# Normalising the first head group's attention output during the second group's projection, with inverse sums broadcast by DMA

A Trainium2 kernel in raw Bass, reviewed for correctness before it was run.

## The reference

~~~python
import numpy as np
import jax
import jax.numpy as jnp
def _softmax(x, axis=-1):
    return jax.nn.softmax(x, axis=axis)
def _gelu(x):
    return jax.nn.gelu(x, approximate=True)
def _silu(x):
    return jax.nn.silu(x)
def _sigmoid(x):
    return jax.nn.sigmoid(x)
def _layernorm(x, axis=-1, eps=1e-5):
    m = jnp.mean(x, axis=axis, keepdims=True)
    v = jnp.var(x, axis=axis, keepdims=True)
    return (x - m) / jnp.sqrt(v + eps)
def _scatter_add(tgt, idx, src, axis=0):
    return tgt.at[idx].add(src)
def _segment_sum(src, seg, n):
    return jax.ops.segment_sum(src, seg, n)
kernel_name = 'mk_conv_seq_d2_conv_nchw256_17440b'
def setup_inputs(seed: int = 0):
    np.random.seed(seed)
    _w = jnp.asarray
    def _rec_inputs():
        import jax
        import jax.numpy as jnp
        _gk = jax.random.key(seed)
        x = -0.0005207 + 1.001 * jax.random.normal(jax.random.fold_in(_gk, 1), (2, 256, 64, 64), jnp.float32)
        return x
    x = _rec_inputs()
    def _L0_conv_setup():
        import jax, jax.numpy as jnp
        import numpy as np
        B, C, H, W = (2, 256, 64, 64)
        NUM_HEADS = 8
        key = jax.random.key(seed)
        k1, k2, k3 = jax.random.split(key, 3)
        x = jax.random.normal(k1, (B, C, H, W), dtype=jnp.float32)
        w_qkv = jax.random.normal(k2, (3 * C, C), dtype=jnp.float32) * (1.0 / np.sqrt(C))
        w_proj = jax.random.normal(k3, (C, C), dtype=jnp.float32) * (1.0 / np.sqrt(C))
        return {'x': x, 'w_qkv': w_qkv, 'w_proj': w_proj}
    _L0_conv_all = _L0_conv_setup()
    _L0_conv_in = {k: v for k, v in _L0_conv_all.items() if k in ('w_qkv', 'w_proj', )}
    del _L0_conv_all
    def _L1_conv_setup():
        import jax, jax.numpy as jnp
        import numpy as np
        B, C, H, W = (8, 256, 64, 64)
        CM = C // 4
        CI = C - CM
        EPS = 1e-05
        def _conv1x1(t, w, b):
            return jnp.einsum('bchw,oc->bohw', t, w) + b[None, :, None, None]
        def _maxpool2(t):
            b, c, h, w = t.shape
            return t.reshape(b, c, h // 2, 2, w // 2, 2).max(axis=(3, 5))
        key = jax.random.key(seed)
        ks = jax.random.split(key, 12)
        return {'x': jax.random.normal(ks[0], (B, C, H, W), dtype=jnp.float32), 'g_w': jax.random.normal(ks[1], (C, C), dtype=jnp.float32) * 0.05, 'g_b': jax.random.normal(ks[2], (C,), dtype=jnp.float32) * 0.01, 'theta_w': jax.random.normal(ks[3], (CM, CM), dtype=jnp.float32) * 0.1, 'theta_b': jax.random.normal(ks[4], (CM,), dtype=jnp.float32) * 0.01, 'phi_w': jax.random.normal(ks[5], (CM, CI), dtype=jnp.float32) * 0.06, 'phi_b': jax.random.normal(ks[6], (CM,), dtype=jnp.float32) * 0.01, 'W_w': jax.random.normal(ks[7], (C, C), dtype=jnp.float32) * 0.05, 'W_b': jax.random.normal(ks[8], (C,), dtype=jnp.float32) * 0.01, 'bn_gamma': jax.random.normal(ks[9], (C,), dtype=jnp.float32) * 0.1 + 1.0, 'bn_beta': jax.random.normal(ks[10], (C,), dtype=jnp.float32) * 0.01, 'bn_mean': jax.random.normal(ks[11], (C,), dtype=jnp.float32) * 0.1, 'bn_var': jnp.ones((C,), dtype=jnp.float32)}
    _L1_conv_all = _L1_conv_setup()
    _L1_conv_in = {k: v for k, v in _L1_conv_all.items() if k in ('g_w', 'g_b', 'theta_w', 'theta_b', 'phi_w', 'phi_b', 'W_w', 'W_b', 'bn_gamma', 'bn_beta', 'bn_mean', 'bn_var', )}
    del _L1_conv_all
    return {
        "x": x,
        "L0_conv_w_qkv": _L0_conv_in["w_qkv"],
        "L0_conv_w_proj": _L0_conv_in["w_proj"],
        "L1_conv_g_w": _L1_conv_in["g_w"],
        "L1_conv_g_b": _L1_conv_in["g_b"],
        "L1_conv_theta_w": _L1_conv_in["theta_w"],
        "L1_conv_theta_b": _L1_conv_in["theta_b"],
        "L1_conv_phi_w": _L1_conv_in["phi_w"],
        "L1_conv_phi_b": _L1_conv_in["phi_b"],
        "L1_conv_W_w": _L1_conv_in["W_w"],
        "L1_conv_W_b": _L1_conv_in["W_b"],
        "L1_conv_bn_gamma": _L1_conv_in["bn_gamma"],
        "L1_conv_bn_beta": _L1_conv_in["bn_beta"],
        "L1_conv_bn_mean": _L1_conv_in["bn_mean"],
        "L1_conv_bn_var": _L1_conv_in["bn_var"],
    }
def reference(x, L0_conv_w_qkv, L0_conv_w_proj, L1_conv_g_w, L1_conv_g_b, L1_conv_theta_w, L1_conv_theta_b, L1_conv_phi_w, L1_conv_phi_b, L1_conv_W_w, L1_conv_W_b, L1_conv_bn_gamma, L1_conv_bn_beta, L1_conv_bn_mean, L1_conv_bn_var):
    import jax
    import jax.numpy as jnp
    def _L0_conv_ref(x, w_qkv, w_proj):
        import jax, jax.numpy as jnp
        import numpy as np
        B, C, H, W = (2, 256, 64, 64)
        NUM_HEADS = 8
        b, c, h, w = x.shape
        hd = NUM_HEADS
        d = c // hd
        n = h * w
        qkv = jnp.einsum('oc,bchw->bohw', w_qkv, x)
        q, k, v = jnp.split(qkv, 3, axis=1)
        def reshape(t):
            return t.reshape(b, hd, d, n)
        q, k, v = map(reshape, (q, k, v))
        scores = jnp.einsum('bhdi,bhdj->bhij', q, k) / jnp.sqrt(jnp.asarray(d, x.dtype))
        attn = jax.nn.softmax(scores, axis=-1)
        out = jnp.einsum('bhij,bhdj->bhdi', attn, v)
        out = out.reshape(b, c, h, w)
        return jnp.einsum('oc,bchw->bohw', w_proj, out) + x
    def _L1_conv_ref(x, g_w, g_b, theta_w, theta_b, phi_w, phi_b, W_w, W_b, bn_gamma, bn_beta, bn_mean, bn_var):
        import jax, jax.numpy as jnp
        import numpy as np
        B, C, H, W = (8, 256, 64, 64)
        CM = C // 4
        CI = C - CM
        EPS = 1e-05
        def _conv1x1(t, w, b):
            return jnp.einsum('bchw,oc->bohw', t, w) + b[None, :, None, None]
        def _maxpool2(t):
            b, c, h, w = t.shape
            return t.reshape(b, c, h // 2, 2, w // 2, 2).max(axis=(3, 5))
        b, c, h, w = x.shape
        ci = c // 4
        mask_ch = x[:, :ci]
        img_ch = x[:, ci:]
        g_x = _maxpool2(_conv1x1(x, g_w, g_b)).reshape(b, c, -1).transpose(0, 2, 1)
        theta_x = _conv1x1(mask_ch, theta_w, theta_b).reshape(b, ci, -1).transpose(0, 2, 1)
        phi_x = _maxpool2(_conv1x1(img_ch, phi_w, phi_b)).reshape(b, ci, -1)
        f = jnp.einsum('bnc,bcm->bnm', theta_x, phi_x)
        f_div_C = jax.nn.softmax(f, axis=-1)
        y = jnp.einsum('bnm,bmc->bnc', f_div_C, g_x)
        y = y.transpose(0, 2, 1).reshape(b, c, h, w)
        W_y = _conv1x1(y, W_w, W_b)
        inv = jax.lax.rsqrt(bn_var + EPS)
        W_y = (W_y - bn_mean[None, :, None, None]) * (inv * bn_gamma)[None, :, None, None] + bn_beta[None, :, None, None]
        return W_y + x
    def _gn(v, G=32, eps=1e-5):
        B_, C_, H_, W_ = v.shape
        g = v.reshape(B_, G, C_ // G, H_, W_)
        m = jnp.mean(g, axis=(2, 3, 4), keepdims=True)
        s = jnp.var(g, axis=(2, 3, 4), keepdims=True)
        return ((g - m) / jnp.sqrt(s + eps)).reshape(v.shape)
    def _ln_c(v, eps=1e-6):
        m = jnp.mean(v, axis=1, keepdims=True)
        s = jnp.var(v, axis=1, keepdims=True)
        return (v - m) / jnp.sqrt(s + eps)
    def _ln_t(v, eps=1e-5):
        m = jnp.mean(v, axis=-1, keepdims=True)
        s = jnp.var(v, axis=-1, keepdims=True)
        return (v - m) / jnp.sqrt(s + eps)
    def _to_tokens(v):
        B_, C_, H_, W_ = v.shape
        return v.reshape(B_, C_, H_ * W_).transpose(0, 2, 1)
    def _from_tokens(t, like):
        B_, C_, H_, W_ = like.shape
        return t.transpose(0, 2, 1).reshape(B_, C_, H_, W_)
    x = _L0_conv_ref(x, L0_conv_w_qkv, L0_conv_w_proj)
    x = _L1_conv_ref(x, L1_conv_g_w, L1_conv_g_b, L1_conv_theta_w, L1_conv_theta_b, L1_conv_phi_w, L1_conv_phi_b, L1_conv_W_w, L1_conv_W_b, L1_conv_bn_gamma, L1_conv_bn_beta, L1_conv_bn_mean, L1_conv_bn_var)
    return x
_drawn_inputs = setup_inputs
def setup_inputs(seed=0):
    import zlib
    import numpy as np
    out = dict(_drawn_inputs(seed))
    spreads = {'L1_conv_bn_var': (1.0, 0.2)}
    factors = {'L1_conv_g_b': 8.0,
     'L1_conv_theta_b': 8.0,
     'L1_conv_phi_b': 8.0,
     'L1_conv_W_b': 7.242,
     'L1_conv_bn_beta': 6.689}
    for name, (base, spread) in spreads.items():
        noise = np.random.default_rng([zlib.crc32(name.encode()), seed]).standard_normal(out[name].shape)
        drawn = base * np.exp(spread * noise) if base else spread * noise
        out[name] = jnp.asarray(drawn.astype(out[name].dtype))
    for name, factor in factors.items():
        out[name] = (out[name] * factor).astype(out[name].dtype)
    return out
~~~

## The kernel before

This version passed the check below.

Parts that the change does not touch are left out, as marked.

~~~python
from collections import namedtuple
from contextlib import ExitStack
import concourse.bass as bass
from concourse import mybir
ALU = mybir.AluOpType
ACT = mybir.ActivationFunctionType
AX = mybir.AxisListType
F32 = mybir.dt.float32
F16 = mybir.dt.float16
BF16 = mybir.dt.bfloat16
I32 = mybir.dt.int32
B, C, H, W = 2, 256, 64, 64
N = H * W
CT = C // 128
HEADS, D = 8, 32
G = 4
NG = HEADS // G
CH = 512
NC = N // CH
JT = N // 128
CM = C // 4
M = N // 4
MT = M // 128
LP = G * CH // 128
EPS = 1e-5
QS = 16.0
MW = 1024.0
MW1 = 256.0
SCORE1 = 1.0 / (QS * QS)
PS = 1024.0
WS = 256.0
YS = 1.0 / (QS * WS)
LIMIT = 60.0
SCORE = 1.0 / (QS * QS * float(D) ** 0.5)
RING = 8
LAG = 2
SUM_D = [2, 6, 9, 13, 16, 20, 23, 27]
SUM_V = [j for j in range(JT) if j not in SUM_D]
ADDS = len(SUM_V) - 1
PV_FROM = 2
PV_MORE = [8, 14, 20, 26]
def adds_through(j):
    return max(1, sum(1 for t in SUM_V if t <= j) - 1)
def halves_by(i):
    return sum(3 if k in PV_MORE else 2 for k in range(PV_FROM, i + 1))
TERMS = [(0, 0), (0, 1), (1, 0)]
SIDES = [("g", c, k) for c in range(NC) for k in range(CT)] + [("gt", m, 0) for m in range(MT)]
SIDES.insert(16, ("turn", 0, 0))
TURNED = SIDES.index(("turn", 0, 0))
FIRST = 3
SIDES_AT = [[] for _ in range(JT)]
for _s in range(FIRST, len(SIDES)):
    SIDES_AT[(_s - FIRST) * (JT - 1) // (len(SIDES) - FIRST)].append(_s)
assert SUM_V[:2] == [0, 1] and halves_by(JT - 1) == 2 * JT and JT % RING == 0
Part = namedtuple("Part", "tensor tensor_end scalar vector vector_end gpsimd sync sems signals")
KB = 1024
def conv_seq(nc, x, wqkv, wproj, gw, tw, pw, ww, vectors, biases, out, r_dram, r1_dram):
    x_v = x.rearrange("b (t p) n -> b p t n", p=128)
    out_v = out.rearrange("b (t p) n -> b p t n", p=128)
    with ExitStack() as root:
# ... lines 61 to 64 left out
        def sb(ctx, name, shape, dt=F32):
            return ctx.enter_context(nc.sbuf_tensor(unique(name), shape, dt))
        def sem(ctx, name):
            return ctx.enter_context(nc.semaphore(unique(name)))
        scores6 = root.enter_context(nc.psum_tensor("scores6", [128, 6 * CH], F32))
        bank = [scores6[:, i * 3 * CH:(i + 1) * 3 * CH] for i in range(2)]
        psOL = root.enter_context(nc.psum_tensor("psOL", [128, 2 * CH], F32))
        psO, psL = psOL[:, 0:CH], psOL[:, CH:2 * CH]
        def slot(i):
            return scores6[:, (i % 6) * CH:(i % 6 + 1) * CH]
        wq = [sb(root, f"wq_{n}", [128, CT, 3 * C], F16) for n in ("hi", "lo")]
# ... lines 76 to 83 left out
        X = sb(root, "X", [128, CT, N])
        O = sb(root, "O", [128, CT, N])
# ... lines 86 to 88 left out
        L = sb(root, "L", [128, CH])
# ... lines 90 to 97 left out
        RING_AT = 48 * KB
        LATE = 82 * KB
        Q = view(0, (1, 2, N), F16)[:, 0]
        K = view(16 * KB, (1, 2, N), F16)[:, 0]
        V = view(32 * KB, (1, JT, G * D))[:, 0]
        QK = view(0, (2, 2, N), F16)
        Xh = view(RING_AT, (1, CT, N), F16)[:, 0]
        Xl = view(RING_AT + 16 * KB, (1, CT, N), F16)[:, 0]
        sq = [view(80 * KB + 2 * KB * k, (1, 2, CH), BF16)[:, 0] for k in range(2)]
        most = view(84 * KB, (1, 2, CH), BF16)[:, 0]
        top = view(86 * KB, (1, 1, CH), BF16)[:, 0, 0]
        P = view(RING_AT, (1, RING * G, CH))[:, 0]
        acc = view(RING_AT + 64 * KB, (1, G, CH))[:, 0]
        accD = view(RING_AT + 72 * KB, (1, G, CH))[:, 0]
        wq32 = view(RING_AT + 40 * KB, (1, CT, 3 * C))[:, 0]
        cw32 = view(RING_AT + 48 * KB, (1, CT, CM + CM + C))[:, 0]
        tw_sb, pw_sb, gw_sb = cw32[:, 0, 0:CM], cw32[:, :, CM:2 * CM], cw32[:, :, 2 * CM:]
        s_wq = sem(root, "s_wq")
        s_wqs = sem(root, "s_wqs")
        s_w = sem(root, "s_w")
# ... lines 118 to 133 left out
        LOADED = 16 * (len(loads) + len(small))
        SPREAD = 2 + 16 * 2 * G
        once = [s_wq, s_wqs, s_w, s_zero, s_sp, s_id, s_hd, s_cw, s_sq0, s_bn, s_clean, s_past] + s_x
        def load_x(sp, b, c):
            cs = slice(c * CH, (c + 1) * CH)
            sp.dma_start(X[:, :, cs], x_v[b, :, :, cs]).then_inc(s_x[c], 16)
        def end_phase(sems):
            with nc.Block() as block:
                @block.gpsimd
# ... lines 143 to 161 left out
        def sync_setup(sp):
# ... lines 163 to 173 left out
            for r in range(2 * G):
                g, h = divmod(r, G)
                sp.dma_start(spread[32 * g + h:32 * g + h + 1, h * D:(h + 1) * D], ones[0:1, :]).then_inc(s_sp, 16)
        def gpsimd_setup(pool):
            nc.gpsimd.memset(ident[:], 0.0).then_inc(s_id, 1)
# ... lines 179 to 181 left out
        def vector_setup(dve):
            nc.vector.memset(cw32[:, :, 0:CM], 0.0).then_inc(s_zero, 1)
            nc.vector.memset(pw_sb[:, 0, :], 0.0).then_inc(s_zero, 1)
            nc.vector.memset(ones[:], 1.0).then_inc(s_sp, 1)
            nc.vector.memset(spread[:], 0.0).then_inc(s_sp, 1)
            nc.vector.memset(heads[:], 0.0).then_inc(s_hd, 1)
            dve.wait_ge(s_hd, 1)
# ... lines 189 to 192 left out
            nc.vector.scalar_tensor_tensor(out=wq[1][:], in0=wq32, scalar=WS, in1=wq[0][:],
                                           op0=ALU.mult, op1=ALU.subtract).then_inc(s_wqs, 1)
        def scalar_setup(act):
            act.wait_ge(s_wq, 16)
# ... lines 197 to 203 left out
        def vector_weights(dve):
            dve.wait_ge(s_w, LOADED)
            nc.vector.tensor_scalar(sA[:, :, 0], col[:, :, 5], EPS, None, ALU.add).then_inc(s_bn, 1)
            dve.wait_ge(s_bn, 1)
            nc.vector.reciprocal(sA[:, :, 1], sA[:, :, 0]).then_inc(s_bn, 1)
            dve.wait_ge(s_cw, 1)
            nc.vector.scalar_tensor_tensor(out=cw[1][:], in0=cw32, scalar=WS, in1=cw[0][:],
                                           op0=ALU.mult, op1=ALU.subtract).then_inc(s_cw, 1)
        def vector_deviation(dve):
            dve.wait_ge(s_sq0, 1)
            nc.vector.tensor_tensor(sA[:, :, 1], sA[:, :, 0], col[:, :, 2], ALU.mult).then_inc(s_bn, 1)
            nc.vector.tensor_tensor(col[:, :, 6], col[:, :, 1], col[:, :, 4], ALU.subtract).then_inc(s_bn, 1)
            dve.wait_ge(s_bn, 4)
            nc.vector.tensor_tensor(col[:, :, 7], col[:, :, 6], sA[:, :, 1], ALU.mult).then_inc(s_bn, 1)
            dve.wait_ge(s_bn, 5)
            nc.vector.tensor_tensor(sA[:, :, 2], col[:, :, 7], col[:, :, 3], ALU.add).then_inc(s_bn, 1)
            nc.vector.tensor_scalar(sA[:, :, 3], sA[:, :, 1], 1.0 / (PS * QS), None, ALU.mult).then_inc(s_bn, 1)
            dve.wait_ge(s_bn, 7)
        def projection(g):
            s_mm = sem(root, f"s_mm_{g}")
            s_ev = sem(root, f"s_ev_{g}")
            s_hi = sem(root, f"s_hi_{g}")
            s_xh = sem(root, f"s_xh_{g}")
            s_xl = sem(root, f"s_xl_{g}")
            s_sq = sem(root, f"s_sqr_{g}")
            s_nx = sem(root, f"s_nx_{g}")
            s_vm = sem(root, f"s_vm_{g}")
            s_ve = sem(root, f"s_ve_{g}")
            def both_units(c):
                return scores6[:, 3 * c % 6 * CH:(3 * c % 6 + 2) * CH].rearrange("p (k n) -> p k n", n=CH)
            def tensor(pe, between):
                def unit(c, k):
                    w = 3 * c + k
                    if w >= 6:
                        pe.wait_ge(s_ev, c - 1)
                    outs = slice(k * C + g * 128, k * C + (g + 1) * 128)
                    for n, (wp, xp) in enumerate(((0, Xh), (1, Xh), (0, Xl))):
                        if n == 0:
                            pe.wait_ge(s_xh, c + 1)
                        if n == 2:
                            pe.wait_ge(s_xl, c + 1)
                        for t in range(CT):
                            last = nc.tensor.matmul(slot(w), wq[wp][:, t, outs], xp[:, t, c * CH:(c + 1) * CH],
                                                    start=(n == 0 and t == 0), stop=(n == 2 and t == CT - 1))
                    last.then_inc(s_mm, 1)
                def value_unit(c):
                    if c >= 2:
                        pe.wait_ge(s_ve, c - 1)
                    for r in range(4):
                        js = slice((4 * c + r) * 128, (4 * c + r + 1) * 128)
                        for t in range(CT):
                            for n, (xp, wp) in enumerate(((Xh, 0), (Xh, 1), (Xl, 0))):
                                last = nc.tensor.matmul(
                                    slot(3 * c + 2)[:, r * 128:(r + 1) * 128], xp[:, t, js],
                                    wq[wp][:, t, 2 * C + g * 128:2 * C + (g + 1) * 128],
                                    start=(t == 0 and n == 0), stop=(t == CT - 1 and n == 2))
                    last.then_inc(s_vm, 1)
                for c in range(NC):
                    unit(c, 0)
# ... lines 263 to 266 left out
            def scalar(act, loaded, room, q_free):
                def high(c):
                    cs = slice(c * CH, (c + 1) * CH)
                    if loaded:
                        act.wait_ge(s_x[c], loaded)
                    nc.scalar.activation(Xh[:, :, cs], X[:, :, cs], ACT.Copy, scale=QS).then_inc(s_xh, 1)
                if room:
                    room(act)
                high(0)
                for c in range(NC):
                    cs = slice(c * CH, (c + 1) * CH)
                    if c + 1 < NC:
                        high(c + 1)
                    act.wait_ge(s_mm, 2 * c + 2)
                    if c == 0 and q_free:
                        act.wait_ge(*q_free)
                    nc.scalar.activation(QK[:, :, 0, cs], both_units(c), ACT.Copy, scale=1.0 / WS).then_inc(s_hi, 1)
                    if c >= 2:
                        act.wait_ge(s_nx, max(1, c - 2))
                    act.wait_ge(s_hi, c + 1)
                    nc.scalar.activation(sq[c % 2], QK[:, :, 0, cs], ACT.Square).then_inc(s_sq, 1)
                    act.wait_ge(s_vm, c + 1)
                    nc.scalar.activation(V[:, 4 * c:4 * c + 4, :].rearrange("p j n -> p (j n)"), slot(3 * c + 2),
                                         ACT.Copy, scale=1.0 / (QS * WS)).then_inc(s_ve, 1)
            def vector(dve, between):
                def largest(c):
                    dve.wait_ge(s_sq, c + 1)
                    if c >= 2:
                        dve.wait_ge(s_nx, c - 1)
                    nc.vector.tensor_tensor(most, most if c >= 2 else sq[0], sq[c % 2], ALU.max).then_inc(s_nx, 1)
                def low(c):
                    cs = slice(c * CH, (c + 1) * CH)
                    dve.wait_ge(s_xh, c + 1)
                    nc.vector.scalar_tensor_tensor(out=Xl[:, :, cs], in0=X[:, :, cs], scalar=QS, in1=Xh[:, :, cs],
                                                   op0=ALU.mult, op1=ALU.subtract).then_inc(s_xl, 1)
                low(0)
                if between:
                    between(dve)
                for c in range(NC):
                    cs = slice(c * CH, (c + 1) * CH)
                    if c + 1 < NC:
                        low(c + 1)
                    dve.wait_ge(s_hi, c + 1)
                    nc.vector.scalar_tensor_tensor(out=QK[:, :, 1, cs], in0=both_units(c), scalar=1.0 / WS,
                                                   in1=QK[:, :, 0, cs], op0=ALU.mult, op1=ALU.subtract
                                                   ).then_inc(s_ev, 1)
                    if c >= 2:
                        largest(c - 1)
                largest(NC - 1)
                dve.wait_ge(s_nx, NC - 1)
                nc.vector.tensor_tensor(top, most[:, 0, :], most[:, 1, :], ALU.max).then_inc(s_nx, 1)
            sems = [s_mm, s_ev, s_hi, s_xh, s_xl, s_sq, s_nx, s_vm, s_ve]
            signals = dict(ev=s_ev, ve=s_ve, nx=s_nx)
            return Part(tensor, None, scalar, vector, None, None, None, sems, signals)
        def attention(g, ready_for, ahead):
            s_ev, s_ve, s_nx = (ready_for.signals[n] for n in ("ev", "ve", "nx"))
            s_dma = [sem(root, f"s_dma{k}_{g}") for k in range(2)]
            s_ready = sem(root, f"s_ready_{g}")
            s_exp = sem(root, f"s_exp_{g}")
            s_pv = sem(root, f"s_pv_{g}")
            s_add = sem(root, f"s_add_{g}")
            s_sum = sem(root, f"s_sum_{g}")
            s_o_free = sem(root, f"s_o_free_{g}")
# ... lines 330 to 341 left out
            def sums_of_dma(pe, c):
                pe.wait_ge(s_o_free, c + 1)
                for k in range(2):
                    pe.wait_ge(s_dma[k], 16 * len(SUM_D) * (c + 1))
                for h in range(G):
                    last = nc.tensor.matmul(both[h * D:(h + 1) * D, :], ones[:], accD[:, h, :], start=True, stop=False)
                last.then_inc(s_sum, 1)
            def tensor(pe, free):
                def scores(c, j):
# ... lines 351 to 353 left out
                    if c == 0 and j % 4 == 0:
                        pe.wait_ge(s_ev, j // 4 + 1)
                    for n, (kp, qp) in enumerate(TERMS):
                        for h in range(G):
# ... lines 358 to 360 left out
                    last.then_inc(s_ready, 1)
                def values(c, j, lo, hi):
                    if j == 0 and lo == 0 and c:
                        pe.wait_ge(s_l_free, c)
# ... lines 365 to 372 left out
                if free:
                    pe.wait_ge(*free)
                pe.wait_ge(s_ev, NC - 1)
                pe.wait_ge(s_ve, NC - 1)
                scores(0, 0)
                pe.wait_ge(s_ev, NC)
                pe.wait_ge(s_ve, NC)
                for n in range(1, LAG):
                    pe.wait_ge(s_exp, 2 * n - 1)
                    scores(0, n)
                for n in range(NC * JT):
# ... lines 384 to 389 left out
                    if n == 0:
                        pe.wait_ge(s_nx, NC)
                        nc.tensor.matmul(both, heads[:], top, start=True, stop=True).then_inc(s_tr, 1)
                    if n == 1:
                        pe.wait_ge(s_b, 2)
# ... lines 395 to 415 left out
            def slot_free(act, m):
                c, j = divmod(m, JT)
                act.wait_ge(s_pv, m + 1)
                if j in SUM_D:
                    for k in range(2):
                        act.wait_ge(s_dma[k], 16 * (c * len(SUM_D) + SUM_D.index(j) + 1))
                else:
                    act.wait_ge(s_add, c * ADDS + adds_through(j))
            def room(act):
                for m in range(NC * JT - RING, NC * JT - RING + 5):
                    slot_free(act, m)
            def scalar(act):
                for n in range(NC * JT):
                    r = n % RING * G
                    act.wait_ge(s_ready, n + 1)
                    if n >= RING:
                        slot_free(act, n - RING)
                    nc.scalar.activation(P[:, r, :], lead, ACT.Exp, scale=SCORE).then_inc(s_exp, 1)
                    nc.scalar.activation(P[:, r + 1:r + G, :], bank[n % 2].rearrange("p (u n) -> p u n", n=CH),
                                         ACT.Exp, scale=SCORE).then_inc(s_exp, 1)
            def output_out(dve, c):
                dve.wait_ge(s_pv, (c + 1) * JT)
                nc.vector.tensor_copy(O[:, g, c * CH:(c + 1) * CH], both).then_inc(s_o_free, 1)
            def sums_out(dve, c):
                dve.wait_ge(s_sum, (c + 1) * 2)
                if c:
                    dve.wait_ge(s_out, 16 * c)
                elif ahead:
                    dve.wait_ge(ahead.signals["out"], 16 * NC)
                nc.vector.tensor_copy(L[:], both).then_inc(s_l_free, 1)
            def vector(dve, at, room):
                dve.wait_ge(s_tr, 1)
                nc.vector.tensor_reduce(bound[:, 0:1], both, AX.X, ALU.max).then_inc(s_b, 1)
                dve.wait_ge(s_b, 1)
                nc.vector.tensor_tensor(bound[:, 2:3], bound[:, 0:1], bound[:, 0:1], ALU.mult).then_inc(s_b, 1)
                dve.wait_ge(s_tr, 2)
                nc.vector.tensor_reduce(worst[:, at:at + 1], both[0:1, 0:128], AX.X, ALU.max).then_inc(s_b, 1)
                if room:
                    dve.wait_ge(*room)
                for c in range(NC):
                    if c:
                        sums_out(dve, c - 1)
                    for n in range(ADDS):
# ... lines 459 to 470 left out
                        if n == ADDS // 2 and c:
                            dve.wait_ge(s_out, 16 * c)
                            nc.vector.reciprocal(Ls[:, g, c - 1:c, :], Ls[:, g, c - 1:c, :]).then_inc(s_inv, 1)
            def vector_end(dve):
                sums_out(dve, NC - 1)
            def gpsimd(pool, clean):
                for c in range(NC):
# ... lines 478 to 480 left out
                    for i, j in enumerate(SUM_D):
                        for k in range(2):
# ... lines 483 to 486 left out
                            if i == 0:
                                if c:
                                    pool.wait_ge(s_sum, c * 2 - 1)
                                elif ahead:
                                    pool.wait_ge(ahead.signals["sum"], NC * 2 - 1)
                                nc.gpsimd.dma_start(dst, src).then_inc(s_dma[k], 16)
                            else:
                                pool.wait_ge(s_dma[k], 16 * (c * len(SUM_D) + i))
                                nc.gpsimd.dma_start(dst, src, accum_op=ALU.add).then_inc(s_dma[k], 16)
                for k in range(2):
                    pool.wait_ge(s_dma[k], 16 * NC * len(SUM_D))
                pool.dma_reset(range(s_dma[0].num, s_dma[1].num + 1))
            def sync(sp, b, following=None):
                for c in range(NC):
                    if c == NC - 1:
# ... lines 502 to 514 left out
        def second_layer(behind, homes):
# ... lines 516 to 535 left out
            TA = view(LATE, (1, 1, N), F16)[:, 0, 0]
            TB = view(LATE + 8 * KB, (1, 1, N), F16)[:, 0, 0]
            PA = view(LATE + 16 * KB, (1, 1, M), F16)[:, 0, 0]
            PB = view(LATE + 18 * KB, (1, 1, M), F16)[:, 0, 0]
# ... lines 540 to 584 left out
            ROWS = [0, 1, NC - 1, NC]
            q = CH // 4
            SZ = [3, 3, 2]
            NE = len(SZ)
            HALF = JT // 2
            def rows_of(c):
                return 0 if c < ROWS[1] else 1 if c < ROWS[2] else 2
            def two_banks(i):
                k = (i + 1) % 3
                return scores6[:, k * 2 * CH:(k + 1) * 2 * CH]
            def spread_to(c):
                return psOL if c else scores6[:, 4 * CH:6 * CH]
            def side_bank(s):
                return (psO, psL)[s % 2]
            def gpsimd(pool, b, clean):
                if b is not None:
                    pool.wait_ge(behind.signals["sum"], NC * 2)
                nc.gpsimd.memset(TB[CM:128, :].bitcast(F32), 0.0).then_inc(s_pad, 1)
                nc.gpsimd.memset(PB[CM:128, :].bitcast(F32), 0.0).then_inc(s_pad, 1)
                pool.wait_ge(s_pad, 2)
                nc.gpsimd.memset(PB[CM:CM + 1, :], MW1).then_inc(s_pad, 1)
# ... lines 606 to 611 left out
                if clean:
                    pool.wait_ge(s_e0, JT)
                    pool.wait_ge(s_r1, 32)
                    pool.wait_ge(s_row, 32)
                    pool.wait_ge(s_s, 1)
                    pool.wait_ge(s_t, 2)
                    clean(pool)
            def tensor(pe, b, between):
                def broadcast(c):
                    pe.wait_ge(s_rc[rows_of(c)], 16 * NG)
                    if c:
                        pe.wait_ge(s_norm, c)
                    if c == 1 and between:
                        pe.wait_ge(behind.signals["l_free"], NC)
                    for g in range(NG):
                        rows = slice(32 * g, 32 * g + G)
                        last = nc.tensor.matmul(spread_to(c)[:, g * CH:(g + 1) * CH], spread[rows, :],
                                                Rr[rows, c * CH:(c + 1) * CH], start=True, stop=True)
                    last.then_inc(s_bc, 1)
                def project(c, t):
                    u = CT * c + t
                    pe.wait_ge(s_norm, c + 1)
                    if u >= 4:
                        pe.wait_ge(s_ev, u - 3)
                    for k in range(CT):
                        last = nc.tensor.matmul(slot(u % 4), wp_sb[:, k, t * 128:(t + 1) * 128],
                                                O[:, k, c * CH:(c + 1) * CH], start=(k == 0), stop=(k == CT - 1))
                    last.then_inc(s_mm, 1)
                def theta_phi(c):
                    pe.wait_ge(s_yl, CT * c + CT)
# ... lines 642 to 649 left out
                def side(s):
# ... lines 651 to 653 left out
                    else:
                        pe.wait_ge(s_norm, NC)
                    if kind == "g":
                        outs = slice(2 * CM + 128 * k, 2 * CM + 128 * (k + 1))
# ... lines 658 to 674 left out
                if between:
                    pe.wait_ge(behind.signals["exp"], 2 * NC * JT)
                broadcast(0)
                if between:
# ... lines 679 to 694 left out
                for i in range(JT):
                    for s in SIDES_AT[i]:
                        side(s)
                    if i == 0:
                        pe.wait_ge(s_ev, CT * NC)
                        pe.wait_ge(s_lo, NC - 1)
                    if i == 1:
# ... lines 702 to 761 left out
            def scalar(act, b):
# ... lines 763 to 773 left out
                def theta_high(c):
                    act.wait_ge(s_th, c + 1)
                    for rows in (TA, TB):
                        nc.scalar.activation(rows[0:CM, c * CH:(c + 1) * CH], th[:, c % 2, :], ACT.Copy,
                                             scale=QS).then_inc(s_hi, 1)
                def phi_high(k):
                    ks = slice(k * M // 2, (k + 1) * M // 2)
                    act.wait_ge(s_ph, (k + 1) * NC // 2)
                    for rows in (slice(0, CM), slice(CM, 128)):
                        nc.scalar.activation(PA[rows, ks], ph[:, ks], ACT.Copy, scale=QS).then_inc(s_pa, 1)
                if b == 0:
                    scalar_deviation(act)
# ... lines 786 to 832 left out
            def results(dve, c):
                ns = bass.ds(c * CH, CH)
                for t in range(CT):
                    dve.wait_ge(s_y, c * 2 + t + 5)
                    nc.vector.scalar_tensor_tensor(
                        out=z[:, t, :], in0=psOL[:, t * CH:(t + 1) * CH], scalar=sA[:, t, 3:4],
                        in1=R1[:, ns], op0=ALU.mult, op1=ALU.mult).then_inc(s_yf, 1)
                    dve.wait_ge(s_yf, c * 2 + t + 3)
                    dve.wait_ge(s_st, c * 32 + 16 * (t + 1))
                    nc.vector.scalar_tensor_tensor(
                        out=res[:, t, :], in0=z[:, t, :], scalar=sA[:, t, 2:3],
                        in1=X[:, t, ns], op0=ALU.add, op1=ALU.add).then_inc(s_res, 1)
            def vector(dve, b, between):
                def normalise(c):
                    cs = slice(c * CH, (c + 1) * CH)
                    dve.wait_ge(s_bc, c + 1)
                    nc.vector.tensor_tensor(O[:, :, cs], O[:, :, cs],
                                            spread_to(c).rearrange("p (g n) -> p g n", n=CH), ALU.mult
                                            ).then_inc(s_norm, 1)
                def residual(u):
                    c, t = divmod(u, CT)
                    cs = slice(c * CH, (c + 1) * CH)
                    dve.wait_ge(s_mm, u + 1)
                    nc.vector.tensor_tensor(X[:, t, cs], X[:, t, cs], slot(u % 4), ALU.add).then_inc(s_ev, 1)
                def low(u):
                    c, t = divmod(u, CT)
                    cs = slice(c * CH, (c + 1) * CH)
# ... lines 860 to 867 left out
                def phi_pool(c):
                    dve.wait_ge(s_tp, c + 1)
                    largest(keys[:, c % 2, :], slot(4 + c % 2)[CM:128, :]).then_inc(s_pool, 1)
                def phi(c):
                    dve.wait_ge(s_pool, c + 1)
                    nc.vector.tensor_scalar(ph[:, c * q:(c + 1) * q], keys[:, c % 2, :], YS, tb_sb[:, 1:2],
                                            ALU.mult, ALU.add).then_inc(s_ph, 1)
                def phi_low(k):
                    ks = slice(k * M // 2, (k + 1) * M // 2)
                    dve.wait_ge(s_pa, 2 * k + 1)
                    nc.vector.scalar_tensor_tensor(out=PB[0:CM, ks], in0=ph[:, ks], scalar=QS, in1=PA[0:CM, ks],
                                                   op0=ALU.mult, op1=ALU.subtract).then_inc(s_pb, 1)
                def theta_low(c):
                    cs = slice(c * CH, (c + 1) * CH)
                    dve.wait_ge(s_hi, 2 * c + 1)
                    nc.vector.scalar_tensor_tensor(out=TA[CM:128, cs], in0=th[:, c % 2, :], scalar=QS,
                                                   in1=TA[0:CM, cs], op0=ALU.mult, op1=ALU.subtract
# ... lines 885 to 899 left out
                def values_of(s):
                    kind, x, k = SIDES[s]
                    if kind == "g":
                        dve.wait_ge(s_free, s + 1)
                        nc.vector.tensor_scalar(Gp[:, k, x * q:(x + 1) * q], pooled[:, s % 2, :], YS,
                                                col[:, k, 0:1], ALU.mult, ALU.add).then_inc(s_gp, 1)
                dve.sem_inc(s_l, 2 * NE)
                dve.sem_inc(s_y, 4)
# ... lines 908 to 912 left out
                for c in range(NC + 1):
                    if c == 1:
                        for n in range(NG):
                            dve.wait_ge(homes[n], 16 * NC if b is not None else 16)
                        nc.vector.reciprocal(Ls[:, :, NC - 1, :], Ls[:, :, NC - 1, :]).then_inc(s_rec, 1)
                    if c >= 2:
# ... lines 919 to 954 left out
                dve.wait_ge(s_tr, 1)
                nc.vector.tensor_copy(m16T[:, 1, :], psL[0:HALF, 0:128]).then_inc(s_t, 1)
                dve.wait_ge(s_tr, 2)
                nc.vector.tensor_copy(sumT[:], psO[0:JT, 0:128]).then_inc(s_t, 1)
                def lows(c, p):
                    for k in range(NE):
                        ms = slice(3 * k, 3 * k + SZ[k])
                        dve.wait_ge(s_h, c * NE + k + 1)
                        nc.vector.scalar_tensor_tensor(
                            out=Pl[:, p, ms, :], in0=P32[:, p, ms, :], scalar=PS, in1=Ph[:, p, ms, :],
                            op0=ALU.mult, op1=ALU.subtract).then_inc(s_l, 1)
                if b == 0:
                    vector_deviation(dve)
# ... lines 968 to 971 left out
                with dve.Fori(0, NC // 2 - 1) as i:
                    lows(2 * i + 2, 0)
                    results(dve, 2 * i + 1)
                    lows(2 * i + 3, 1)
                    results(dve, 2 * i + 2)
            def vector_end(dve):
                results(dve, NC - 1)
            def sync(sp, b, dram, following):
                def rows(k):
                    cs = slice(ROWS[k] * CH, ROWS[k + 1] * CH)
                    for g in range(NG):
                        sp.dma_start(Rr[32 * g:32 * g + G, cs], r_dram[dram, g * G:(g + 1) * G, cs]).then_inc(s_rc[k], 16)
                sp.wait_ge(s_rec, 1)
                for g in range(NG):
                    sp.dma_start(r_dram[dram, g * G:(g + 1) * G, N - CH:N], Ls[:, g, NC - 1, :]).then_inc(s_back, 16)
                sp.wait_ge(s_back, 16 * NG)
                rows(2)
                sp.dma_start(ww_sb, ww.rearrange("(t p) o -> p t o", p=128)).then_inc(s_ww, 16)
                sp.wait_ge(s_ww, 16)
                sp.wait_ge(s_free, TURNED + 1)
# ... lines 992 to 1000 left out
                    for t in range(CT):
                        sp.wait_ge(s_res, c * 2 + t + 1)
                        sp.dma_start(out_v[dram, :, t, c * CH:(c + 1) * CH], res[:, t, :]).then_inc(s_st, 16)
                    if following is not None:
                        load_x(sp, following, c)
                sp.wait_ge(s_st, 16 * (CT * NC + 1))
            def rows_ahead(sp, dram):
                for k in range(2):
                    cs = slice(ROWS[k] * CH, ROWS[k + 1] * CH)
                    for g in range(NG):
                        sp.dma_start(Rr[32 * g:32 * g + G, cs], r_dram[dram, g * G:(g + 1) * G, cs]).then_inc(s_rc[k], 16)
            sems = [s_ww, s_back, s_rec, s_bc, s_norm, s_mm, s_ev, s_yh, s_yl, s_pad, s_tp, s_th, s_hi, s_lo, s_pool, s_ph,
                    s_pa, s_pb, s_side, s_free, s_gp, s_gh, s_s0, s_mx, s_m16, s_mb, s_e0, s_n, s_tr, s_t, s_row, s_r1,
                    s_s, s_e, s_h, s_l, s_y, s_yf, s_res, s_st] + s_rc
            signals = dict(rows=rows_ahead, yf=s_yf, st=s_st)
            return Part(tensor, None, scalar, vector, vector_end, gpsimd, sync, sems, signals)
        project = [projection(g) for g in range(NG)]
        attend = []
        for g in range(NG):
# ... lines 1020 to 1030 left out
        CLEAN = 2
        with nc.Block() as block:
# ... lines 1033 to 1049 left out
            def _(act):
                scalar_setup(act)
                for b in range(B):
                    if b:
                        act.wait_ge(s_clean, CLEAN * b - 1)
                        act.sem_inc(s_past, 1)
                    project[0].scalar(act, 16 * (b + 1), None, (layer1.signals["yf"], CT * NC + 2) if b else None)
                    if b == 0:
                        scalar_weights(act)
                    attend[0].scalar(act)
                    project[1].scalar(act, None, attend[0].signals["room"], None)
                    attend[1].scalar(act)
                    if b:
                        act.wait_ge(s_clean, CLEAN * b)
                        act.sem_inc(s_past, 1)
                    layer1.scalar(act, b)
            @block.vector
            def _(dve):
                vector_setup(dve)
                for b in range(B):
                    if b:
                        dve.wait_ge(s_clean, CLEAN * b - 1)
                        dve.sem_inc(s_past, 1)
                    project[0].vector(dve, layer1.vector_end if b else None)
                    if b == 0:
                        vector_weights(dve)
                    attend[0].vector(dve, NG * b, (layer1.signals["st"], 16 * (CT * NC + 1)) if b else None)
                    project[1].vector(dve, attend[0].vector_end)
                    attend[1].vector(dve, NG * b + 1, None)
                    if b:
                        dve.wait_ge(s_clean, CLEAN * b)
                        dve.sem_inc(s_past, 1)
                    layer1.vector(dve, b, attend[1].vector_end)
                layer1.vector_end(dve)
                nc.vector.tensor_reduce(worst[:, B * NG:B * NG + 1], worst[:, 0:B * NG], AX.X, ALU.max).then_inc(s_bn, 1)
                dve.wait_ge(s_bn, 8)
                nc.vector.tensor_scalar(safe[:], worst[:, B * NG:B * NG + 1], (LIMIT / SCORE) ** 2, None, ALU.is_le
# ... lines 1087 to 1094 left out
                    layer1.gpsimd(pool, b, clean_first if b + 1 < B else None)
            @block.sync
            def _(sp):
                sync_setup(sp)
                for b in range(B):
                    if b:
                        sp.wait_ge(s_clean, CLEAN * b - 1)
                        sp.sem_inc(s_past, 1)
                    attend[0].sync(sp, b)
                    if b:
                        sp.wait_ge(s_clean, CLEAN * b)
                        sp.sem_inc(s_past, 1)
                    attend[1].sync(sp, b, lambda sp: layer1.signals["rows"](sp, b))
                    layer1.sync(sp, b, b, b + 1 if b + 1 < B else None)
        end_phase(once + first_sems + layer1.sems)
        def general(b):
            with ExitStack():
                for g in range(NG):
                    with nc.Block() as block:
# ... lines 1114 to 1128 left out
                    with ExitStack() as c2:
# ... lines 1130 to 1145 left out
                        for h in range(G):
                            rows = slice(h * D, (h + 1) * D)
                            with nc.Block() as block:
# ... lines 1149 to 1168 left out
                                def _(pe):
# ... lines 1170 to 1179 left out
                                    pe.wait_ge(s_t, 1)
                                    nc.tensor.transpose(psL[0:JT, 0:128], mcol[:, :], ident[:, :]).then_inc(s_t, 1)
                                @block.scalar
                                def _(act):
# ... lines 1184 to 1262 left out
def kernel(**inputs):
# ... lines 1264 to 1275 left out
    for name, a in zip(("x", "w_qkv", "w_proj", "g_w", "theta_w", "phi_w", "W_w", "vectors", "biases"), laid_out):
        a = _np.ascontiguousarray(a)
        arrays[f"in_{name}"] = a
        args.append(nc.dram_tensor(f"in_{name}", a.shape, _mybir.dt.from_np(a.dtype), kind="ExternalInput").ap())
    args.append(nc.dram_tensor("out", (B, C, N), _mybir.dt.float32, kind="ExternalOutput").ap())
    args.append(nc.dram_tensor("att_inv", (B, HEADS, N), _mybir.dt.float32, kind="Internal").ap())
    args.append(nc.dram_tensor("pool_inv", (B, 1, N), _mybir.dt.float32, kind="Internal").ap())
# ... lines 1283 to 1286 left out
~~~

## The change

Layer 1 used to begin by normalising both head groups' attention output, chunk by chunk, with a matmul that spread the inverse sums over partitions. The change moves group 0's first seven chunks into the second projection: the sync queue broadcasts the inverse sums from `r_dram` straight onto 128 partitions in `Rf`, and VectorE multiplies `O[:, 0, cs]` between its other projection work. Layer 1 is left with group 1 for those chunks and both groups for the last, so each spread but the last needs one PSUM bank and alternate banks can overlap. `Rf` borrows ring slots that are idle during the projection, and ScalarE waits for the last multiply before it refills them.

~~~diff
--- before.py
+++ after.py
@@ -42,8 +42,10 @@
 def adds_through(j):
     return max(1, sum(1 for t in SUM_V if t <= j) - 1)
 def halves_by(i):
     return sum(3 if k in PV_MORE else 2 for k in range(PV_FROM, i + 1))
+SUMS = 2
+FIRST_ROWS = [(0, 3), (3, NC - 1)]
 TERMS = [(0, 0), (0, 1), (1, 0)]
 SIDES = [("g", c, k) for c in range(NC) for k in range(CT)] + [("gt", m, 0) for m in range(MT)]
 SIDES.insert(16, ("turn", 0, 0))
 TURNED = SIDES.index(("turn", 0, 0))
@@ -104,8 +106,9 @@
         Xh = view(RING_AT, (1, CT, N), F16)[:, 0]
         Xl = view(RING_AT + 16 * KB, (1, CT, N), F16)[:, 0]
         sq = [view(80 * KB + 2 * KB * k, (1, 2, CH), BF16)[:, 0] for k in range(2)]
         most = view(84 * KB, (1, 2, CH), BF16)[:, 0]
+        Rf = view(88 * KB, (1, 1, (NC - 1) * CH))[:, 0, 0]
         top = view(86 * KB, (1, 1, CH), BF16)[:, 0, 0]
         P = view(RING_AT, (1, RING * G, CH))[:, 0]
         acc = view(RING_AT + 64 * KB, (1, G, CH))[:, 0]
         accD = view(RING_AT + 72 * KB, (1, G, CH))[:, 0]
@@ -228,8 +231,10 @@
             s_sq = sem(root, f"s_sqr_{g}")
             s_nx = sem(root, f"s_nx_{g}")
             s_vm = sem(root, f"s_vm_{g}")
             s_ve = sem(root, f"s_ve_{g}")
+            s_rf = sem(root, f"s_rf_{g}")
+            s_nf = sem(root, f"s_nf_{g}")
             def both_units(c):
                 return scores6[:, 3 * c % 6 * CH:(3 * c % 6 + 2) * CH].rearrange("p (k n) -> p k n", n=CH)
             def tensor(pe, between):
                 def unit(c, k):
@@ -287,9 +292,19 @@
                     nc.scalar.activation(sq[c % 2], QK[:, :, 0, cs], ACT.Square).then_inc(s_sq, 1)
                     act.wait_ge(s_vm, c + 1)
                     nc.scalar.activation(V[:, 4 * c:4 * c + 4, :].rearrange("p j n -> p (j n)"), slot(3 * c + 2),
                                          ACT.Copy, scale=1.0 / (QS * WS)).then_inc(s_ve, 1)
-            def vector(dve, between):
+            def spread_first(sp, b):
+                sp.wait_ge(attend[0].signals["sum"], SUMS * NC)
+                for lo, hi in FIRST_ROWS:
+                    cs = slice(lo * CH, hi * CH)
+                    sp.dma_start(Rf[:, cs], r_dram[b, 0:G, cs].unsqueeze(1).broadcast_to([G, D, (hi - lo) * CH])
+                                 ).then_inc(s_rf, 16)
+            def normalise_first(dve, c):
+                cs = slice(c * CH, (c + 1) * CH)
+                dve.wait_ge(s_rf, 16 * (1 + sum(1 for lo, hi in FIRST_ROWS if hi <= c)))
+                nc.vector.tensor_tensor(O[:, 0, cs], O[:, 0, cs], Rf[:, cs], ALU.mult).then_inc(s_nf, 1)
+            def vector(dve, between, first=False):
                 def largest(c):
                     dve.wait_ge(s_sq, c + 1)
                     if c >= 2:
                         dve.wait_ge(s_nx, c - 1)
@@ -311,14 +326,16 @@
                                                    in1=QK[:, :, 0, cs], op0=ALU.mult, op1=ALU.subtract
                                                    ).then_inc(s_ev, 1)
                     if c >= 2:
                         largest(c - 1)
+                    if c and first:
+                        normalise_first(dve, c - 1)
                 largest(NC - 1)
                 dve.wait_ge(s_nx, NC - 1)
                 nc.vector.tensor_tensor(top, most[:, 0, :], most[:, 1, :], ALU.max).then_inc(s_nx, 1)
-            sems = [s_mm, s_ev, s_hi, s_xh, s_xl, s_sq, s_nx, s_vm, s_ve]
-            signals = dict(ev=s_ev, ve=s_ve, nx=s_nx)
-            return Part(tensor, None, scalar, vector, None, None, None, sems, signals)
+            sems = [s_mm, s_ev, s_hi, s_xh, s_xl, s_sq, s_nx, s_vm, s_ve, s_rf, s_nf]
+            signals = dict(ev=s_ev, ve=s_ve, nx=s_nx, nf=s_nf)
+            return Part(tensor, None, scalar, vector, None, None, spread_first, sems, signals)
         def attention(g, ready_for, ahead):
             s_ev, s_ve, s_nx = (ready_for.signals[n] for n in ("ev", "ve", "nx"))
             s_dma = [sem(root, f"s_dma{k}_{g}") for k in range(2)]
             s_ready = sem(root, f"s_ready_{g}")
@@ -423,12 +440,14 @@
                     act.wait_ge(s_add, c * ADDS + adds_through(j))
             def room(act):
                 for m in range(NC * JT - RING, NC * JT - RING + 5):
                     slot_free(act, m)
-            def scalar(act):
+            def scalar(act, emptied):
                 for n in range(NC * JT):
                     r = n % RING * G
                     act.wait_ge(s_ready, n + 1)
+                    if n == 5 and emptied:
+                        act.wait_ge(*emptied)
                     if n >= RING:
                         slot_free(act, n - RING)
                     nc.scalar.activation(P[:, r, :], lead, ACT.Exp, scale=SCORE).then_inc(s_exp, 1)
                     nc.scalar.activation(P[:, r + 1:r + G, :], bank[n % 2].rearrange("p (u n) -> p u n", n=CH),
@@ -591,10 +610,12 @@
                 return 0 if c < ROWS[1] else 1 if c < ROWS[2] else 2
             def two_banks(i):
                 k = (i + 1) % 3
                 return scores6[:, k * 2 * CH:(k + 1) * 2 * CH]
+            def groups_of(c):
+                return range(NG) if c == NC - 1 else [1]
             def spread_to(c):
-                return psOL if c else scores6[:, 4 * CH:6 * CH]
+                return slot(5) if c == 0 else psOL if c == NC - 1 else (psO, psL)[c % 2]
             def side_bank(s):
                 return (psO, psL)[s % 2]
             def gpsimd(pool, b, clean):
                 if b is not None:
@@ -617,16 +638,18 @@
                     pool.wait_ge(s_t, 2)
                     clean(pool)
             def tensor(pe, b, between):
                 def broadcast(c):
-                    pe.wait_ge(s_rc[rows_of(c)], 16 * NG)
-                    if c:
+                    pe.wait_ge(s_rc[rows_of(c)], 16 * len(groups_of(c)))
+                    if c == NC - 1:
                         pe.wait_ge(s_norm, c)
+                    elif c >= 3:
+                        pe.wait_ge(s_norm, c - 1)
                     if c == 1 and between:
                         pe.wait_ge(behind.signals["l_free"], NC)
-                    for g in range(NG):
+                    for n, g in enumerate(groups_of(c)):
                         rows = slice(32 * g, 32 * g + G)
-                        last = nc.tensor.matmul(spread_to(c)[:, g * CH:(g + 1) * CH], spread[rows, :],
+                        last = nc.tensor.matmul(spread_to(c)[:, n * CH:(n + 1) * CH], spread[rows, :],
                                                 Rr[rows, c * CH:(c + 1) * CH], start=True, stop=True)
                     last.then_inc(s_bc, 1)
                 def project(c, t):
                     u = CT * c + t
@@ -845,10 +868,10 @@
             def vector(dve, b, between):
                 def normalise(c):
                     cs = slice(c * CH, (c + 1) * CH)
                     dve.wait_ge(s_bc, c + 1)
-                    nc.vector.tensor_tensor(O[:, :, cs], O[:, :, cs],
-                                            spread_to(c).rearrange("p (g n) -> p g n", n=CH), ALU.mult
+                    part = O[:, NG - len(groups_of(c)):NG, cs]
+                    nc.vector.tensor_tensor(part, part, spread_to(c).rearrange("p (g n) -> p g n", n=CH), ALU.mult
                                             ).then_inc(s_norm, 1)
                 def residual(u):
                     c, t = divmod(u, CT)
                     cs = slice(c * CH, (c + 1) * CH)
@@ -978,9 +1001,9 @@
                 results(dve, NC - 1)
             def sync(sp, b, dram, following):
                 def rows(k):
                     cs = slice(ROWS[k] * CH, ROWS[k + 1] * CH)
-                    for g in range(NG):
+                    for g in groups_of(ROWS[k]):
                         sp.dma_start(Rr[32 * g:32 * g + G, cs], r_dram[dram, g * G:(g + 1) * G, cs]).then_inc(s_rc[k], 16)
                 sp.wait_ge(s_rec, 1)
                 for g in range(NG):
                     sp.dma_start(r_dram[dram, g * G:(g + 1) * G, N - CH:N], Ls[:, g, NC - 1, :]).then_inc(s_back, 16)
@@ -1006,9 +1029,9 @@
                 sp.wait_ge(s_st, 16 * (CT * NC + 1))
             def rows_ahead(sp, dram):
                 for k in range(2):
                     cs = slice(ROWS[k] * CH, ROWS[k + 1] * CH)
-                    for g in range(NG):
+                    for g in groups_of(ROWS[k]):
                         sp.dma_start(Rr[32 * g:32 * g + G, cs], r_dram[dram, g * G:(g + 1) * G, cs]).then_inc(s_rc[k], 16)
             sems = [s_ww, s_back, s_rec, s_bc, s_norm, s_mm, s_ev, s_yh, s_yl, s_pad, s_tp, s_th, s_hi, s_lo, s_pool, s_ph,
                     s_pa, s_pb, s_side, s_free, s_gp, s_gh, s_s0, s_mx, s_m16, s_mb, s_e0, s_n, s_tr, s_t, s_row, s_r1,
                     s_s, s_e, s_h, s_l, s_y, s_yf, s_res, s_st] + s_rc
@@ -1055,11 +1078,11 @@
                         act.sem_inc(s_past, 1)
                     project[0].scalar(act, 16 * (b + 1), None, (layer1.signals["yf"], CT * NC + 2) if b else None)
                     if b == 0:
                         scalar_weights(act)
-                    attend[0].scalar(act)
+                    attend[0].scalar(act, None)
                     project[1].scalar(act, None, attend[0].signals["room"], None)
-                    attend[1].scalar(act)
+                    attend[1].scalar(act, (project[1].signals["nf"], NC - 1))
                     if b:
                         act.wait_ge(s_clean, CLEAN * b)
                         act.sem_inc(s_past, 1)
                     layer1.scalar(act, b)
@@ -1073,9 +1096,9 @@
                     project[0].vector(dve, layer1.vector_end if b else None)
                     if b == 0:
                         vector_weights(dve)
                     attend[0].vector(dve, NG * b, (layer1.signals["st"], 16 * (CT * NC + 1)) if b else None)
-                    project[1].vector(dve, attend[0].vector_end)
+                    project[1].vector(dve, attend[0].vector_end, True)
                     attend[1].vector(dve, NG * b + 1, None)
                     if b:
                         dve.wait_ge(s_clean, CLEAN * b)
                         dve.sem_inc(s_past, 1)
@@ -1100,8 +1123,9 @@
                     if b:
                         sp.wait_ge(s_clean, CLEAN * b - 1)
                         sp.sem_inc(s_past, 1)
                     attend[0].sync(sp, b)
+                    project[1].sync(sp, b)
                     if b:
                         sp.wait_ge(s_clean, CLEAN * b)
                         sp.sem_inc(s_past, 1)
                     attend[1].sync(sp, b, lambda sp: layer1.signals["rows"](sp, b))
~~~

## The check

The check is the build for the chip, then a run in the instruction-level simulator with its race detector on. The run must end, and the outputs must be finite and agree with the reference within bounds. The ways it can end:

A. it passes
B. a data race: two accesses to the same memory (SBUF, PSUM or DRAM) that nothing orders, a PSUM bank conflict among them
C. a semaphore race: a wait that different increments can meet, or an increment or clear that is not ordered with a wait and can change what the wait sees
D. deadlock or hang: instructions wait on each other for ever, whether the build finds the cycle, the simulator stops, or the run times out
E. NaN or inf turns up in an output or on the way
F. wrong values: finite, but they differ from the reference by more than the check allows
G. a read of memory that was never written or still holds another tile's data, or an access out of bounds
H. the build refuses the kernel: no space, an operand or instruction that the hardware rules do not allow, or a check of the builder such as low-precision accumulation
I. the chip stops the program with an error

## The review, before the run

**Space for `Rf`.** It covers 88 to 102 KB. A ring slot is 8 KB from 48 KB, so `Rf` lies in slots 5 and 6. `Xh`, `Xl`, `sq`, `most` and `top` end by 87 KB. The old readers of slots 5 and 6 are PV matmuls, VectorE adds and accumulate DMAs. `sp.wait_ge(attend[0].signals["sum"], SUMS * NC)` waits for 16, which the last sum matmuls give. The visible one waits on `s_o_free` and both `s_dma`; the one over `acc` must wait on `s_add`, in lines not shown. Safe on that basis.

**Refilling slots 5 and 6.** `normalise_first` runs for chunks 0 to 6, so `s_nf` reaches 7. `if n == 5 and emptied` waits for `NC - 1` = 7 before the exp that writes slot 5. Safe.

**`O`.** `output_out` is ordered before the multiply through `s_o_free`, PE, `s_sum` and the wait in `vector_end`. Layer 1's PE reads are ordered through `s_nf`, ScalarE, `s_exp` and PE's wait for `2 * NC * JT`. Safe.

**`r_dram`.** Rows 0 to 6 of group 0 are written in `attend[0].sync`, which precedes on the same queue. Its completion wait is not shown. The old `rows_ahead` read the same rows later from SP, so a wait very probably exists there.

**PSUM in layer 1.** Chunk 0 uses slot 5 after all exps. Chunks 1 to 6 alternate psL and psO. `s_norm >= c - 1` from c = 3 means normalise c-2, the last user of that bank, is done. Chunk 7 takes both banks after `s_norm >= 7`. Chunk 1 waits for `l_free`, which also covers chunk 2. Safe.

**`s_rc` counts.** `groups_of(ROWS[k])` issues 1, 1 and 2 DMAs, giving 16, 16 and 32. The waits are `16 * len(groups_of(c))`. They match.

**Shapes.** The broadcast source is [4, 32, n] and the destination [128, n], with partition h*32+d as in `O`. `part` and the rearranged spread agree at one group and at two.

**Deadlock.** SP needs `l_free` from `vector_end`, which VectorE runs before its first `s_rf` wait. No cycle was found.

**Fallback path.** `general` may still expect layer 1 to normalise group 0. These inputs give a score bound far under `LIMIT`, so that path should not run.

**Least trusted place: `s_rf`.** `spread_first` issues two DMAs back to back, for chunks 0 to 2 and 3 to 6. Both do `.then_inc(s_rf, 16)`, with no wait between them. VectorE then waits `16 * (1 + sum(1 for lo, hi in FIRST_ROWS if hi <= c))`: 16 for c = 0, 1, 2 and 32 for c = 3 to 6.

The wait for 32 is sound. The wait for 16 is not: each DMA's +16 arrives as separate contributions, so 16 can be made of, say, 12 from the first and 4 from the second. VectorE may then read `Rf[:, 0:CH]` before the first transfer has landed. The Trainium skill's DMA page describes this case, two DMAs in flight on one semaphore, and asks for one semaphore per transfer in flight. The same issuing queue does not order completion.

The older code avoids this pattern. `s_x[c]` has a semaphore per chunk and `s_rc[k]` one per row range. `results` waits `c * 32 + 16 * (t + 1)`, the full total issued on `s_st` so far, one DMA more than reuse of `res` needs. `s_rf` breaks that rule, and no other semaphore separates the two transfers. A semaphore per entry of `FIRST_ROWS`, or a wait on SP between the two, would close it.

Chances: A 15%, B 9%, C 68%, D 2%, E 1%, F 2%, G 1%, H 2%, I 0%.

Forecast: C

## The result

The version failed with a semaphore race.

~~~text
SemaphoreRace: DVE (I-29452) waits for semaphore $140 s_rf_1 >= 16, which can be met by SP (I-34376) (incremented it to 16) and also by SP (I-34377) (incremented it to 32): on hardware the wait may pass after either.
~~~

## The repair

A later version passed the same check. Against the failing version:

~~~diff
--- before.py
+++ after.py
@@ -226,19 +226,19 @@
             s_mm = sem(root, f"s_mm_{g}")
             s_ev = sem(root, f"s_ev_{g}")
             s_hi = sem(root, f"s_hi_{g}")
             s_xh = sem(root, f"s_xh_{g}")
             s_xl = sem(root, f"s_xl_{g}")
             s_sq = sem(root, f"s_sqr_{g}")
             s_nx = sem(root, f"s_nx_{g}")
             s_vm = sem(root, f"s_vm_{g}")
             s_ve = sem(root, f"s_ve_{g}")
-            s_rf = sem(root, f"s_rf_{g}")
+            s_rf = [sem(root, f"s_rf{k}_{g}") for k in range(len(FIRST_ROWS))]
             s_nf = sem(root, f"s_nf_{g}")
             def both_units(c):
                 return scores6[:, 3 * c % 6 * CH:(3 * c % 6 + 2) * CH].rearrange("p (k n) -> p k n", n=CH)
             def tensor(pe, between):
                 def unit(c, k):
                     w = 3 * c + k
                     if w >= 6:
                         pe.wait_ge(s_ev, c - 1)
                     outs = slice(k * C + g * 128, k * C + (g + 1) * 128)
@@ -289,25 +289,25 @@
                     if c >= 2:
                         act.wait_ge(s_nx, max(1, c - 2))
                     act.wait_ge(s_hi, c + 1)
                     nc.scalar.activation(sq[c % 2], QK[:, :, 0, cs], ACT.Square).then_inc(s_sq, 1)
                     act.wait_ge(s_vm, c + 1)
                     nc.scalar.activation(V[:, 4 * c:4 * c + 4, :].rearrange("p j n -> p (j n)"), slot(3 * c + 2),
                                          ACT.Copy, scale=1.0 / (QS * WS)).then_inc(s_ve, 1)
             def spread_first(sp, b):
                 sp.wait_ge(attend[0].signals["sum"], SUMS * NC)
-                for lo, hi in FIRST_ROWS:
+                for k, (lo, hi) in enumerate(FIRST_ROWS):
                     cs = slice(lo * CH, hi * CH)
                     sp.dma_start(Rf[:, cs], r_dram[b, 0:G, cs].unsqueeze(1).broadcast_to([G, D, (hi - lo) * CH])
-                                 ).then_inc(s_rf, 16)
+                                 ).then_inc(s_rf[k], 16)
             def normalise_first(dve, c):
                 cs = slice(c * CH, (c + 1) * CH)
-                dve.wait_ge(s_rf, 16 * (1 + sum(1 for lo, hi in FIRST_ROWS if hi <= c)))
+                dve.wait_ge(s_rf[sum(1 for lo, hi in FIRST_ROWS if hi <= c)], 16)
                 nc.vector.tensor_tensor(O[:, 0, cs], O[:, 0, cs], Rf[:, cs], ALU.mult).then_inc(s_nf, 1)
             def vector(dve, between, first=False):
                 def largest(c):
                     dve.wait_ge(s_sq, c + 1)
                     if c >= 2:
                         dve.wait_ge(s_nx, c - 1)
                     nc.vector.tensor_tensor(most, most if c >= 2 else sq[0], sq[c % 2], ALU.max).then_inc(s_nx, 1)
                 def low(c):
                     cs = slice(c * CH, (c + 1) * CH)
@@ -326,19 +326,19 @@
                                                    in1=QK[:, :, 0, cs], op0=ALU.mult, op1=ALU.subtract
                                                    ).then_inc(s_ev, 1)
                     if c >= 2:
                         largest(c - 1)
                     if c and first:
                         normalise_first(dve, c - 1)
                 largest(NC - 1)
                 dve.wait_ge(s_nx, NC - 1)
                 nc.vector.tensor_tensor(top, most[:, 0, :], most[:, 1, :], ALU.max).then_inc(s_nx, 1)
-            sems = [s_mm, s_ev, s_hi, s_xh, s_xl, s_sq, s_nx, s_vm, s_ve, s_rf, s_nf]
+            sems = [s_mm, s_ev, s_hi, s_xh, s_xl, s_sq, s_nx, s_vm, s_ve, s_nf] + s_rf
             signals = dict(ev=s_ev, ve=s_ve, nx=s_nx, nf=s_nf)
             return Part(tensor, None, scalar, vector, None, None, spread_first, sems, signals)
         def attention(g, ready_for, ahead):
             s_ev, s_ve, s_nx = (ready_for.signals[n] for n in ("ev", "ve", "nx"))
             s_dma = [sem(root, f"s_dma{k}_{g}") for k in range(2)]
             s_ready = sem(root, f"s_ready_{g}")
             s_exp = sem(root, f"s_exp_{g}")
             s_pv = sem(root, f"s_pv_{g}")
             s_add = sem(root, f"s_add_{g}")
~~~

## Why

**The lines at fault.** `spread_first` loops over `FIRST_ROWS = [(0, 3), (3, NC - 1)]` and issues one DMA per entry on the sync queue. Both end in `.then_inc(s_rf, 16)`, and nothing waits between them. `normalise_first` then waits `dve.wait_ge(s_rf, 16 * (1 + sum(1 for lo, hi in FIRST_ROWS if hi <= c)))`.

With NC = 8 the entries are (0, 3) and (3, 7). For c = 0, 1 and 2 no `hi` is at or below c, so the wait is for 16. For c = 3 to 6 one is, so the wait is for 32.

**How the message comes about.** SP reaches `spread_first` after `attend[0].sync` and passes `sp.wait_ge(attend[0].signals["sum"], SUMS * NC)` once. It then starts both transfers, so both can be in flight together on `s_rf`.

The total is 32, so 32 proves that both have landed. A value of 16 can be supplied by either transfer, because the first need not finish first. The tool says this of `s_rf_1`, the semaphore of `projection(1)`: the wait for 16 "can be met by SP (I-34376) (incremented it to 16) and also by SP (I-34377) (incremented it to 32)". If the transfer of chunks 3 to 6 satisfies the wait, VectorE multiplies `O[:, 0, cs]` by parts of `Rf` that may not have arrived.

**The repair.** Three changed lines remove the fault together:

- `s_rf` becomes a list with one semaphore per entry of `FIRST_ROWS`.
- Each DMA raises its own, `.then_inc(s_rf[k], 16)`.
- The wait becomes `dve.wait_ge(s_rf[sum(1 for lo, hi in FIRST_ROWS if hi <= c)], 16)`, which picks index 0 for c = 0 to 2 and index 1 for c = 3 to 6.

Each semaphore that `spread_first` raises now has one source and receives exactly 16 per batch, so 16 means that this one transfer is complete. That is a cure, since the wait now proves the landing that the read needs.

The `enumerate` supplies `k`. The change to `sems` keeps the new semaphores in the list that the part returns, as `s_rf` was before. No line of the diff is unrelated. The repaired version passed with the `Rf` placement, the ring wait, the PSUM bank scheme and the `s_rc` counts unchanged, so these did not fail the check.

Waiting for 32 before every chunk would also remove the ambiguous wait, at the price of holding chunk 0 for both transfers (not run).

**What is not settled.** The message names one wait instruction, while three trips of `normalise_first` per batch wait for 16; it does not say which this is. No run shows a stale read or a wrong output.

## On a chip

It can do harm on a chip: VectorE could multiply by `Rf` bytes that have not landed and leave wrong values in `O`, with nothing in the code to report it. The Trainium skill's page "DMA: Bandwidth & Descriptors" records stale reads on trn2 from two DMAs sharing a semaphore, and says the sequencer adds 16 − k at once for a hardware-generated DMA on k engines. If the source is carried with its outer dimension of G = 4, k is at most 4, so two issues alone could bring `s_rf` to 24 before any data lands; this is arithmetic from that page and the code, not run.

## The review in hindsight

The forecast was right. The deciding step was to list what raises `s_rf` ("Both do `.then_inc(s_rf, 16)`, with no wait between them") and then work out the wait per chunk as 16 for c = 0, 1, 2 and 32 for c = 3 to 6. That separated the sound full-total wait from the partial one. The comparison with `s_x[c]`, `s_rc[k]` and the full-total wait in `results` showed why those older waits did not have the same fault.

One weakness is real. The example "12 from the first and 4 from the second" understates the exposure. The broadcast source is `[G, D, ...]` with G = 4, which by the skill's rule for k limits each DMA to four engines if the instruction carries that outer dimension. The immediate part alone would then be 12 from each, enough to pass a wait for 16 with no data landed. Counting k would have shown that the wait is weak even when the transfers finish in order.

## What to carry to other kernels

When a change splits one transfer into several on a shared semaphore, list every increment that can be in flight at each wait. Where several transfers can be in flight together, a wait for less than the total of all that can have been issued when it passes does not say which of them finished, even when one queue issued them all. Give each transfer in flight its own semaphore, or wait for the full total of all that can have been issued. Where a DMA issued from SP or ACT has a small outer dimension, also count how much of its 16 arrives at issue.
